# A change to a kernel

A Trainium2 kernel in raw Bass for eight cores. Each change is traced through the code before it is run; then its result is given, and at the end why.

## The inputs

From the reference program:

~~~python
kernel_name = 'mk_sandwich_d1_jaxref_1024_3f47c7'
~~~

The reference program's inputs, by name, type and shape, before any split over the cores:

~~~text
L0_attn_x: float32 [16, 2048, 1024]
L0_attn_Wq: float32 [1024, 1024]
L0_attn_Wk: float32 [1024, 1024]
L0_attn_Wv: float32 [1024, 1024]
L0_attn_Wo: float32 [1024, 1024]
L0_attn_W_gamma: float32 [16]
L0_attn_b_gamma: float32 [16]
L0_attn_W_lambda: float32 [16]
L0_attn_b_lambda: float32 [16]
L0_ffn_ln1_w: float32 [1024]
L0_ffn_ln1_b: float32 [1024]
L0_ffn_w1: float32 [4096, 1024]
L0_ffn_b1: float32 [4096]
L0_ffn_ln2_w: float32 [4096]
L0_ffn_ln2_b: float32 [4096]
L0_ffn_w2: float32 [1024, 4096]
L0_ffn_b2: float32 [1024]
~~~

## The kernel

This version passes the check below. Parts that the changes do not touch are left out, as marked.

~~~python
import numpy as np
import ml_dtypes
import concourse.bass as bass
import concourse.mybir as mybir
from concourse.bass_utils import run_bass_kernel_spmd
from contextlib import ExitStack
F32 = mybir.dt.float32
BF16 = mybir.dt.bfloat16
I16 = mybir.dt.int16
F16 = mybir.dt.float16
F8 = mybir.dt.float8e4
AF = mybir.ActivationFunctionType
ALU = mybir.AluOpType
AX = mybir.AxisListType
D = 1024
H = 16
DK = 64
HID = 4096
CH = 128
MAGIC = 1536.0
BIGM = 12582912.0
PAIR = 2
PT = PAIR * CH
class Lane:
    def __init__(self, eng):
        self.eng = eng
        self.sent = {}
        self.tail = None
    def done(self, inst, sem):
        inst.then_inc(sem, 1)
        self.sent[sem.name] = self.sent.get(sem.name, 0) + 1
        self.tail = (sem, self.sent[sem.name])
    def settle(self):
        if self.tail is not None:
            self.eng.wait_ge(self.tail[0], self.tail[1])
def build_program(n_seq, n_chunks):
    T = n_chunks * CH
    NTOK = n_seq * T
    NTT = n_seq * n_chunks
    NP = NTT // PAIR
    nc = bass.Bass("TRN2", target_bir_lowering=False)
    xd = nc.dram_tensor("x", [NTOK, D], F32, kind="ExternalInput").ap()
    wT_d = [nc.dram_tensor(nm, [D, D], F32, kind="ExternalInput").ap()
            for nm in ("wkT", "wqT", "wvT", "woT")]
    w1T_d = nc.dram_tensor("w1T", [D, HID], F32, kind="ExternalInput").ap()
    w2T_d = nc.dram_tensor("w2T", [HID, D], F32, kind="ExternalInput").ap()
    gl_d = nc.dram_tensor("gl", [4, H], F32, kind="ExternalInput").ap()
    ln_d = nc.dram_tensor("lnp", [4, HID], F32, kind="ExternalInput").ap()
    b1_d = nc.dram_tensor("b1", [1, HID], F32, kind="ExternalInput").ap()
    b2_d = nc.dram_tensor("b2", [1, D], F32, kind="ExternalInput").ap()
    identb_d = nc.dram_tensor("identb", [128, 128], BF16, kind="ExternalInput").ap()
    tri_d = nc.dram_tensor("tri", [128, 128], F32, kind="ExternalInput").ap()
    yd = nc.dram_tensor("y", [NTOK, D], F32, kind="ExternalOutput").ap()
    qw1_s = nc.dram_tensor("qw1s", [D, HID], F8, kind="Internal").ap()
    qw2_s = nc.dram_tensor("qw2s", [HID, D], F8, kind="Internal").ap()
    x2_d = nc.dram_tensor("x2s", [NTOK, D], F32, kind="Internal").ap()
    lt_d = nc.dram_tensor("lts", [NP, 32 * CH], F32, kind="Internal").ap()
    pt_d = nc.dram_tensor("pts", [NP, 2, 2, 8, CH], F32, kind="Internal").ap()
    es = ExitStack()
    def sb(name, shape, dt, stack=es):
        return stack.enter_context(nc.sbuf_tensor("s_" + name, shape, dt))
    def pt(stack, name, shape, dt=F32):
        return stack.enter_context(nc.psum_tensor(name, shape, dt))
    def sem(name):
        return es.enter_context(nc.semaphore("m_" + name))
# ... lines 66 to 73 left out
    QB = [pt(p1, "QBa", [128, 512]), pt(p1, "QBb", [128, 512])]
    AY = pt(p1, "AY", [128, 1024])
    KO = pt(p1, "KO", [128, 1024])
    TB = pt(p1, "TB", [128, 1024], BF16)
    DS = pt(p1, "DS", [128, 512])
    def sb1(name, shape, dt):
        return sb(name, shape, dt, p1)
    wsb = [sb1(n, [128, 8 * D], BF16) for n in ("wk", "wq", "wv", "wo")]
    wk_sb, wq_sb, wv_sb, wo_sb = wsb
    xnT = [sb1("xnT%d" % i, [128, 8 * PT], BF16) for i in range(3)]
    wst = [sb1("wst%d" % i, [128, 1024], F32) for i in range(6)]
    xin = [sb1("xin0", [128, D], F32), sb1("xin1", [128, D], F32)]
    ksq = sb1("ksq", [128, D], F32)
    wqo = [sb1("wqo%d" % i, [128, 1024], F8) for i in range(4)]
    Ktok = [sb1("Ktok%d" % i, [128, PAIR * D], BF16) for i in range(3)]
    Eb = [sb1("E%d" % i, [128, H * CH], F32) for i in range(3)]
    QV = [sb1("QV%d" % i, [128, 8 * 2 * PT], BF16) for i in range(2)]
    tri = sb1("tri", [128, 128], F32)
    w2x = sb1("w2x", [128, 64], F32)
    b2g = sb1("b2g", [128, 64], F32)
    glb = sb1("glb", [128, 4 * H], F32)
    xres = [sb1("xres0", [128, D], F32), sb1("xres1", [128, D], F32)]
    xn = [sb1("xn0", [128, D], BF16), sb1("xn1", [128, D], BF16)]
    Pb = [sb1("Pb%d" % i, [128, 8 * CH], F32) for i in range(2)]
    Qp = sb1("Qp", [128, 8 * CH], BF16)
    Ab = sb1("Ab", [128, H * CH], BF16)
    Vw = sb1("Vw", [128, D], BF16)
    Yfm = sb1("Yfm", [128, D], BF16)
    Sf = sb1("Sf", [128, 512], F32)
    Sbf = sb1("Sbf", [128, D], BF16)
    absacc = sb1("absacc", [128, 64], F32)
    wsum = sb1("wsum", [128, 2], F32)
    ltp = sb1("ltp", [32, 2 * CH], F32)
    ssq = sb1("ssq", [128, 64], F32)
    ksm = sb1("ksm", [128, 64], F32)
    lns = sb1("lns", [128, 32], F32)
    rnk = sb1("rnk", [128, 32], F32)
    kbar = sb1("kbar", [128, 32], F32)
    zg = sb1("zg", [128, 64], F32)
    lz = sb1("lz", [128, 64], F32)
    lr = sb1("lr", [128, 32], F32)
    rho = sb1("rho", [128, 32], F32)
    omr = sb1("omr", [128, 32], F32)
# ... lines 117 to 129 left out
    TP = [pt(p2, "TPa", [128, 1024], F16), pt(p2, "TPb", [128, 1024], F16)]
    def sb2(name, shape, dt):
        return sb(name, shape, dt, p2)
    w1r = sb2("w1r", [128, 8 * HID], F8)
    w2r = sb2("w2r", [128, 32 * D], F8)
    b1x = sb2("b1x", [128, HID], BF16)
    ln1w = sb2("ln1w", [128, D], F16)
# ... lines 137 to 152 left out
    gsq = sb2("gsq", [128, 2 * 4], F32)
    xq = sb2("xq", [128, 6 * D], F32)
    b2x = sb2("b2x", [128, D], F32)
    gel = [sb2("gel0", [128, HID], F16), sb2("gel1", [128, HID], F16)]
    qhfm = sb2("qhfm", [128, HID], BF16)
    fout = sb2("fout", [128, D], F32)
    junk = sb2("junk", [128, 1024], F16)
    p2.close()
    const_in = sem("const_in")
    glb_in = sem("glb_in")
    wst_in = [sem("wst_in%d" % i) for i in range(6)]
    fw_in = [sem("fw_in%d" % i) for i in range(6)]
    wqo_st = [sem("wqo_st%d" % i) for i in range(4)]
    x_in = [sem("x_in%d" % i) for i in range(2)]
    xres_in = [sem("xres_in%d" % i) for i in range(2)]
    x2_st = [sem("x2_st%d" % i) for i in range(2)]
    ltp_st = sem("ltp_st")
    e_in = [sem("e_in%d" % i) for i in range(3)]
    p_in = [sem("p_in%d" % i) for i in range(2)]
    rows_in = sem("rows_in")
    bias_in = sem("bias_in")
    w1_in = [sem("w1_in%d" % i) for i in range(4)]
    w2_in = [sem("w2_in%d" % i) for i in range(4)]
    xq_in = [sem("xq_in%d" % i) for i in range(6)]
    y_st = [sem("y_st%d" % i) for i in range(6)]
    vec_step = sem("vec_step")
    vec_const = sem("vec_const")
    wcast_v = sem("wcast_v")
    v_in = sem("v_in")
    nmr_in = sem("nmr_in")
    kred_done = sem("kred_done")
    gmax = sem("gmax")
    gz_ready = sem("gz_ready")
    lr_ready = sem("lr_ready")
    om_ready = sem("om_ready")
    bias_ready = sem("bias_ready")
    a_done = sem("a_done")
    t_free = sem("t_free")
    qp_ready = sem("qp_ready")
    sf_done = sem("sf_done")
    v_out = sem("v_out")
    fw_abs_v = sem("fw_abs_v")
    fw_q = sem("fw_q")
    wsum_ready = sem("wsum_ready")
    th_ready = sem("th_ready")
    act_step = sem("act_step")
    fw_abs_s = sem("fw_abs_s")
    wcast_s = sem("wcast_s")
    cen_ready = sem("cen_ready")
    xn_ready = sem("xn_ready")
    ksq_done = sem("ksq_done")
    k_out = sem("k_out")
    qv_out = sem("qv_out")
    yfm_out = sem("yfm_out")
    exp_done = sem("exp_done")
# ... lines 208 to 246 left out
    def fw_src(n):
        if n < 32:
            return w1T_d[(n // 4) * 128:(n // 4 + 1) * 128, (n % 4) * 1024:(n % 4 + 1) * 1024]
        return w2T_d[(n - 32) * 128:(n - 31) * 128, :]
    def fw_dst(n):
        if n < 32:
            return qw1_s[(n // 4) * 128:(n // 4 + 1) * 128, (n % 4) * 1024:(n % 4 + 1) * 1024]
        return qw2_s[(n - 32) * 128:(n - 31) * 128, :]
    sum_at = {c: list(range(5 * (c - 1), min(64, 5 * c))) for c in range(1, 14)}
    Q0, Q1 = 14, 29
    round_mid, round_end, clip_mid, clip_end = {}, {}, {}, {}
    for c in range(Q0, Q1 + 1):
        n = 4 * (c - Q0)
        round_mid[c] = list(range(max(0, n - 1), n + 2))
        round_end[c] = [n + 2] if c < Q1 else [n + 2, n + 3]
        clip_mid[c] = list(range(max(0, n - 2), n))
        clip_end[c] = [n, n + 1] if c < Q1 else list(range(n, n + 4))
    def summed_by_vector(n):
        return n % 4 == 0
    def carried(c):
        return c - c // n_chunks
    def xt_at(c):
        return c + 1 if c < 6 else 2 * c - 4
    def vw_at(c):
        return 7 + c + min(c, NTT - 6)
    stage = wst + [Eb[2]]
    def stage_tile(n):
        return stage[n % 6][:, 0:1024]
    def quad(ap, half, par):
        return ap[:, half * 1024:(half + 1) * 1024].rearrange(
            "p (j two t) -> p j two t", two=2, t=CH)[:, :, par, :]
    def row4(ap):
        return ap.rearrange("p (j t) -> p j t", t=CH)
    def sync_program():
        q = nc.sync
        q.dma_start(identb[:], identb_d).then_inc(const_in, 16)
        q.dma_start(tri[:], tri_d).then_inc(const_in, 16)
        q.dma_start(glb[:], gl_d.rearrange("a b -> (a b)").rearrange("(o n) -> o n", o=1)
                    .broadcast_to([128, 64])).then_inc(glb_in, 16)
        def load_x(c):
            if c >= 2:
                q.wait_ge(xn_ready, c - 1)
            q.dma_start(xin[c % 2][:], xd[c * CH:(c + 1) * CH, :]).then_inc(x_in[c % 2], 16)
        def load_w(lo, hi):
            for n in range(lo, hi):
                if n >= 6:
                    if n - 6 >= 24:
                        q.wait_ge(wcast_s, 12 + n - 6 - 23)
                    elif n % 2 == 0:
                        q.wait_ge(wcast_v, (n - 6) // 2 + 1)
                    else:
                        q.wait_ge(wcast_s, (n - 6) // 2 + 1)
                q.dma_start(stage_tile(n), wT_d[n // 8][(n % 8) * 128:(n % 8 + 1) * 128, :]
                            ).then_inc(wst_in[n % 6], 16)
        def store_gates(p):
            q.wait_ge(ltp_ready, p + 1)
            q.dma_start(lt_d[p].rearrange("(r t) -> r t", t=CH), ltp[:, 0:CH]).then_inc(ltp_st, 16)
            for i in range(2):
                q.dma_start(pt_d[p, i].rearrange("hp a t -> a hp t"),
                            ltp[i * 16:(i + 1) * 16, CH:2 * CH]).then_inc(ltp_st, 16)
            q.wait_ge(ltp_st, 48 * (p + 1))
        def spread_e(c):
            p, i = c // 2, c % 2
            if c >= 3:
                q.wait_ge(a_done, 4 * (c - 2))
                q.wait_ge(t_free, vw_at(c - 3))
            q.dma_start(Eb[c % 3][:], lt_d[p:p + 1, i * 16 * CH:(i + 1) * 16 * CH]
                        .broadcast_to([128, 16 * CH])).then_inc(e_in[c % 3], 16)
        def spread_p(c):
            p, i = c // 2, c % 2
            if c >= 2:
                q.wait_ge(qp_ready, carried(c - 2))
                q.wait_ge(sm_done, carried(c - 2))
            for hp in range(2):
                rows = pt_d[p, i, hp].rearrange("a t -> (a t)").rearrange("(o n) -> o n", o=1)
                q.dma_start(Pb[c % 2][hp * 64:(hp + 1) * 64, :],
                            rows.broadcast_to([64, 8 * CH])).then_inc(p_in[c % 2], 16)
        def load_fw(k):
            q.dma_start(wst[k % 6][:], fw_src(k % 64)).then_inc(fw_in[k % 6], 16)
        def next_tile(n):
            if summed_by_vector(n):
                q.wait_ge(fw_abs_v, n // 4 + 1)
            else:
                q.wait_ge(fw_abs_s, n - n // 4)
            load_fw(n + 6)
        def put_tile(n):
            q.wait_ge(fw_q, n + 1)
            q.dma_start(fw_dst(n), wqo[n % 4][:]).then_inc(wqo_st[n % 4], 16)
            if n + 6 < 64:
                load_fw(64 + n + 6)
        load_x(0)
        load_x(1)
        load_w(0, 6)
        load_x(2)
        load_w(6, 8)
        load_x(3)
        load_w(8, 16)
        load_x(4)
        load_w(16, 24)
        load_x(5)
# ... lines 347 to 355 left out
        def load_w2(j):
            q.dma_start(w2r[:, j * 8 * D:(j + 1) * 8 * D].rearrange("p (k n) -> p k n", k=8),
                        qw2_s[j * 1024:(j + 1) * 1024, :].rearrange("(k p) n -> p k n", p=128)
                        ).then_inc(w2_in[j], 16)
        def load_xq(c):
            q.dma_start(xq[:, (c % 6) * D:(c % 6 + 1) * D], x2_d[c * CH:(c + 1) * CH, :]
                        ).then_inc(xq_in[c % 6], 16)
        for c in range(NTT + 1):
            for n in sum_at.get(c - 1, []):
                next_tile(n)
            if 1 <= c and c + 8 < NTT:
                load_x(c + 8)
            if c < NTT:
                if c >= 2:
                    q.wait_ge(x2_st[c % 2], 16 * (c // 2))
                q.dma_start(xres[c % 2][:], xd[c * CH:(c + 1) * CH, :]).then_inc(xres_in[c % 2], 16)
            if c % 2 == 0 and c // 2 + 1 < NP:
                store_gates(c // 2 + 1)
            if c == 0:
                q.wait_ge(wcast_v, 12)
                q.wait_ge(wcast_s, 20)
            if c + 2 < NTT:
                spread_e(c + 2)
# ... lines 379 to 381 left out
            if c >= 1:
                q.wait_ge(x2_ready, c)
                q.dma_start(x2_d[(c - 1) * CH:c * CH, :], xres[(c - 1) % 2][:]
                            ).then_inc(x2_st[(c - 1) % 2], 16)
            for n in clip_end.get(c - 1, []):
                put_tile(n)
            if c + 2 < NTT:
                spread_p(c + 2)
            for n in clip_mid.get(c, []):
                put_tile(n)
            if c == NTT - 2:
                q.wait_ge(k_full, NTT)
                q.wait_ge(qv_full, 8 * NP)
                q.wait_ge(kred_done, NTT)
                for i in range(4):
                    q.wait_ge(wqo_st[i], 16 * 16)
                q.wait_ge(xn_ready, NTT)
                load_xq(0)
                for j in range(4):
                    q.dma_start(
                        w1r[:].rearrange("p (k n) -> p k n", k=8)[:, :, j * 1024:(j + 1) * 1024],
                        qw1_s.rearrange("(k p) n -> p k n", p=128)[:, :, j * 1024:(j + 1) * 1024]
                    ).then_inc(w1_in[j], 16)
                load_xq(1)
                load_w2(0)
                load_w2(1)
                load_xq(2)
        q.wait_ge(o_full, NTT)
# ... lines 410 to 423 left out
        for i in range(6):
            q.wait_ge(y_st[i], 16 * len(range(i, NTT, 6)))
    def gpsimd_program():
        q = nc.gpsimd
        L = Lane(q)
        def step(inst):
            L.done(inst, pool_step)
        def pow_in(c):
            q.wait_ge(v_in, c + 1)
            L.done(q.tensor_tensor(smi[c % 2][:, 1:2], smi[c % 2][:, 0:1], mhalf[:], ALU.pow), r_in)
        def mask(c):
            q.wait_ge(e_in[c % 3], 16 * (c // 3 + 1))
            L.done(q.affine_select(Eb[c % 3][:], Eb[c % 3][:], [[0, H], [1, CH]], ALU.is_ge, -1e30,
                                   base=0, channel_multiplier=-1), mask_done)
# ... lines 438 to 442 left out
        for c in range(NTT + 1):
            if c == NTT - 1:
                q.wait_ge(k_full, NTT)
                q.wait_ge(qv_full, 8 * NP)
                q.wait_ge(fw_q, 64)
                for (dst, row, width) in ((ln1w, 0, D), (ln1b, 1, D), (ln2w, 2, HID), (ln2b, 3, HID)):
                    q.dma_start(dst[:], ln_d[row:row + 1, 0:width].broadcast_to([128, width])
# ... lines 450 to 454 left out
            if c >= 1:
                q.wait_ge(v_out, c)
                L.done(q.tensor_tensor(smo[:, 1:2], smo[:, 0:1], mhalf[:], ALU.pow), r_out)
            if c % 2 and c + 1 < NTT:
                mask(c + 1)
            if c + 7 < NTT:
                pow_in(c + 7)
            if c % 2 and c + 2 < NTT:
                mask(c + 2)
        for c in range(NTT + 2):
# ... lines 465 to 473 left out
        for i in range(6):
            q.wait_ge(y_st[i], 16 * len(range(i, NTT, 6)))
    def tensor_program():
        e = nc.tensor
        tb = 0
        qn = 0
        def in_transposes(c):
            e.wait_ge(xn_ready, c + 1)
            if tb:
                e.wait_ge(t_free, tb)
            for kc in range(8):
                i = e.transpose(TB[:, kc * 128:(kc + 1) * 128], xn[c % 2][:, kc * 128:(kc + 1) * 128],
                                identb[:])
            i.then_inc(xT, 1)
        def k_proj(c):
            e.wait_ge(t_free, xt_at(c))
            if c:
                e.wait_ge(kred_done, min(c, 4))
            if c >= 5:
                e.wait_ge(x2_ready, c - 4)
            if c == 0:
                e.wait_ge(wcast_v, 4)
                e.wait_ge(wcast_s, 4)
            src = xnT[(c // 2) % 3]
            for eh in range(2):
                for kc in range(8):
                    lo = kc * PT + (c % 2) * 128
                    i = e.matmul(KO[:, eh * 512:(eh + 1) * 512], src[:, lo:lo + 128],
                                 wk_sb[:, kc * D + eh * 512:kc * D + (eh + 1) * 512],
                                 start=(kc == 0), stop=(kc == 7))
            i.then_inc(k_full, 1)
        def qv_proj(p, pc):
            if qn >= 2:
                e.wait_ge(qv_out, qn - 1)
            e.wait_ge(t_free, xt_at(2 * p + 1))
            if p == 0 and pc == 0:
                e.wait_ge(wcast_v, 12)
                e.wait_ge(wcast_s, 12)
            for qv in range(2):
                w = (wq_sb, wv_sb)[qv]
                for kc in range(8):
                    i = e.matmul(QB[qn % 2][:, qv * PT:(qv + 1) * PT],
                                 w[:, kc * D + pc * 128:kc * D + (pc + 1) * 128],
                                 xnT[p % 3][:, kc * PT:(kc + 1) * PT],
                                 start=(kc == 0), stop=(kc == 7))
            i.then_inc(qv_full, 1)
        def gates(p):
            e.wait_ge(lr_ready, p + 1)
            if p >= 2:
                e.wait_ge(sf_done, 2 * (p - 1))
            if p == 8:
                e.wait_ge(th_ready, 1)
            e.matmul(DS[:, 0:32], tri[:], lr[:], start=True, stop=True)
            e.matmul(DS[0:32, 64:64 + CH], lr[:], tri[:], start=True, stop=True).then_inc(gl_full, 1)
        def scores(c, half):
            base = (c % 2) * CH
            qv = QV[(c // 2) % 2]
            if half == 0:
                if c:
                    e.wait_ge(yfm_out, c)
                e.wait_ge(qv_out, 8 * (c // 2 + 1))
            else:
                e.wait_ge(a_done, 4 * c + 2)
            for j in range(4):
                for par in range(2):
                    pc = half * 4 + j
                    rows = slice(par * 64, (par + 1) * 64)
                    lo = pc * 2 * PT + base
                    i = e.matmul(AY[:, par * 512 + j * 128:par * 512 + (j + 1) * 128],
                                 qv[rows, lo + PT:lo + PT + CH], qv[rows, lo:lo + CH],
                                 start=True, stop=True)
            i.then_inc(s_full, 1)
        def v_transposes(c):
            qv = QV[(c // 2) % 2]
            e.wait_ge(qv_out, 8 * (c // 2 + 1))
            e.wait_ge(t_free, tb)
            for pc in range(8):
                lo = pc * 2 * PT + PT + (c % 2) * CH
                i = e.transpose(TB[:, pc * 128:(pc + 1) * 128], qv[:, lo:lo + CH], identb[:])
            i.then_inc(vt_full, 1)
        def state_update(c):
            kt = Ktok[(c // 2) % 3]
            e.wait_ge(t_free, vw_at(c))
            if c:
                e.wait_ge(sf_done, c)
            e.wait_ge(bias_ready, min(NP, c // 2 + 2))
            for h in range(H):
                hp, pc = h % 2, h // 2
                lo = (c % 2) * D + h * 64
                i = e.matmul(DS[hp * 64:(hp + 1) * 64, pc * 64:(pc + 1) * 64],
                             Vw[:, h * 64:(h + 1) * 64], kt[:, lo:lo + 64], start=True, stop=True)
            i.then_inc(ds_full, 1)
        def y_out_(c):
# ... lines 567 to 572 left out
            if not first:
                for pc in range(8):
                    e.matmul(AY[:, pc * 128:(pc + 1) * 128], Sbf[:, pc * 128:(pc + 1) * 128],
                             Qp[:, pc * 128:(pc + 1) * 128], start=(pc % 4 == 0), stop=False)
            for pc in range(8):
                for hp in range(2):
                    h = 2 * pc + hp
                    lo = (c % 2) * D + h * 64
                    i = e.matmul(AY[hp * 64:(hp + 1) * 64, pc * 128:(pc + 1) * 128],
                                 kt[:, lo:lo + 64], Ab[:, h * 128:(h + 1) * 128],
                                 start=first, stop=first or pc % 4 == 3)
            i.then_inc(y_full, 1)
        def o_proj(c):
            e.wait_ge(yfm_out, c + 1)
            if c == 0:
                e.wait_ge(wcast_s, 20)
            e.wait_ge(kred_done, min(NTT, c + 5))
            if c >= NTT - 4:
                e.wait_ge(x2_ready, c)
            for eh in range(2):
                for kc in range(8):
                    i = e.matmul(KO[:, eh * 512:(eh + 1) * 512], Yfm[:, kc * 128:(kc + 1) * 128],
                                 wo_sb[:, kc * D + eh * 512:kc * D + (eh + 1) * 512],
                                 start=(kc == 0), stop=(kc == 7))
            i.then_inc(o_full, 1)
        e.wait_ge(const_in, 2 * 16)
        for c in range(5):
            in_transposes(c)
            tb += 1
        k_proj(0)
        k_proj(1)
        in_transposes(5)
        tb += 1
        k_proj(2)
        gates(0)
        k_proj(3)
        for pc in range(8):
            qv_proj(0, pc)
            qn += 1
        for c in range(NTT):
            p, i = c // 2, c % 2
            v_transposes(c)
            tb += 1
            scores(c, 0)
            if p + 1 < NP:
                qv_proj(p + 1, 4 * i)
                qn += 1
            if i == 0 and p + 1 < NP:
                gates(p + 1)
            if p + 1 < NP:
                qv_proj(p + 1, 4 * i + 1)
                qn += 1
            scores(c, 1)
            if c + 4 < NTT:
                k_proj(c + 4)
            if c + 6 < NTT:
                in_transposes(c + 6)
                tb += 1
            state_update(c)
            y_out_(c)
            if p + 1 < NP:
                for k in range(2, 4):
                    qv_proj(p + 1, 4 * i + k)
                    qn += 1
            o_proj(c)
            if c == 13:
                e.wait_ge(wsum_ready, 1)
                e.wait_ge(sf_done, c + 1)
                e.matmul(DS[:, 0:2], ones[:], wsum[:], start=True, stop=True).then_inc(ws_full, 1)
        fills = 0
        def transposes(src, n0):
            if fills >= 2:
                e.wait_ge(t_out, fills - 1)
            for i8 in range(8):
                i = e.transpose(TP[fills % 2][:, i8 * 128:(i8 + 1) * 128],
                                src[:, n0 + i8 * 128:n0 + (i8 + 1) * 128], identh[:])
            i.then_inc(t_full, 1)
        e.wait_ge(qx_ready, 1)
        transposes(h1[0], 0)
        fills += 1
        def ffn1(c, j):
# ... lines 654 to 660 left out
            for half in range(2):
                for kc in range(8):
                    lo = kc * HID + j * 1024 + half * 512
                    i = e.matmul(F1[n % 2][:, half * 512:(half + 1) * 512],
                                 qxfm[c % 2][:, kc * 128:(kc + 1) * 128],
                                 w1r[:, lo:lo + 512], start=(kc == 0), stop=False)
                lo = j * 1024 + half * 512
                i = e.matmul(F1[n % 2][:, half * 512:(half + 1) * 512], dsc[c % 2][:],
# ... lines 669 to 704 left out
    def vector_program():
        e = nc.vector
        L = Lane(e)
        def step(inst):
            L.done(inst, vec_step)
        def moments(src, bns, mv):
            L.settle()
            step(e.bn_stats(bns[:, 0:6], src[:, 0:512]))
            step(e.bn_stats(bns[:, 6:12], src[:, 512:1024]))
            L.settle()
            step(e.bn_aggr(mv[:], bns[:]))
            L.settle()
        def ln_in_a(c):
            e.wait_ge(x_in[c % 2], 16 * (c // 2 + 1))
            if c >= 2:
                e.wait_ge(xn_ready, c - 1)
            moments(xin[c % 2], bns_i, mvi[c % 2])
            L.done(e.tensor_scalar(smi[c % 2][:, 0:1], mvi[c % 2][:, 1:2], 1e-5, None, ALU.add), v_in)
        def ln_in_b(c):
            e.wait_ge(r_in, c + 1)
            L.done(e.scalar_tensor_tensor(smi[c % 2][:, 2:3], mvi[c % 2][:, 0:1], -1.0,
                                          smi[c % 2][:, 1:2], ALU.mult, ALU.mult), nmr_in)
        def ln_out_a(c):
            e.wait_ge(o_full, c + 1)
            moments(KO, bns_o, mvo)
            L.done(e.tensor_scalar(smo[:, 0:1], mvo[:, 1:2], 1e-5, None, ALU.add), v_out)
        def ln_out_b(c):
            e.wait_ge(r_out, c + 1)
            e.wait_ge(xres_in[c % 2], 16 * (c // 2 + 1))
            L.done(e.scalar_tensor_tensor(xres[c % 2][:], KO[:], smo[:, 1:2], xres[c % 2][:],
                                          ALU.mult, ALU.add), x2_ready)
        def unload_xT(c):
            e.wait_ge(xT, c + 1)
            L.done(e.tensor_copy(
                xnT[(c // 2) % 3][:].rearrange("p (k t) -> p k t", k=8)
                [:, :, (c % 2) * 128:(c % 2 + 1) * 128],
                TB[:].rearrange("p (k t) -> p k t", k=8)), t_free)
        def cast_w(n):
            e.wait_ge(wst_in[n % 6], 16 * (n // 6 + 1))
            L.done(e.tensor_copy(wsb[n // 8][:, (n % 8) * D:(n % 8 + 1) * D], stage_tile(n)), wcast_v)
        def centre_w(n):
            col = absacc[:, n - 24:n - 23]
            e.wait_ge(wst_in[n % 6], 16 * (n // 6 + 1))
            step(e.tensor_reduce(col, stage_tile(n), AX.X, ALU.add))
            L.settle()
            L.done(e.tensor_scalar(col, col, -1.0 / D, None, ALU.mult), cen_ready)
        def k_reduce(c):
            lo = ((c // 2) % 2) * 32 + (c % 2) * 16
            e.wait_ge(k_out, c + 1)
            step(e.tensor_reduce(ssq[:, lo:lo + 16], ksq[:].rearrange("p (h j) -> p h j", j=DK),
                                 AX.X, ALU.add))
            L.done(e.tensor_reduce(ksm[:, lo:lo + 16], KO[:].rearrange("p (h j) -> p h j", j=DK),
                                   AX.X, ALU.add), kred_done)
        def gate_max(p):
            lo = (p % 2) * 32
            L.settle()
            L.done(e.tensor_scalar(ssq[:, lo:lo + 32], ssq[:, lo:lo + 32], 1e-24, None, ALU.max),
                   gmax)
        def gate_z(p):
            lo = (p % 2) * 32
            e.wait_ge(rn_ready, p + 1)
            step(e.scalar_tensor_tensor(kbar[:], ksm[:, lo:lo + 32], 1.0 / DK, rnk[:],
                                        ALU.mult, ALU.mult))
            L.settle()
# ... lines 769 to 772 left out
            L.settle()
            step(e.tensor_tensor(zg[:], zg[:], b2g[:], ALU.add))
            L.settle()
            L.done(e.tensor_scalar(zg[:], zg[:], 69.0, None, ALU.min), gz_ready)
        def gate_lr(p):
            e.wait_ge(glz_ready, p + 1)
            if p:
                e.wait_ge(gl_full, p)
                e.wait_ge(rho_ready, p)
            L.done(e.scalar_tensor_tensor(lr[:], lz[:, 0:32], -1.0, lz[:, 32:64],
                                          ALU.mult, ALU.subtract), lr_ready)
        def gate_om(p):
            e.wait_ge(rho_ready, p + 1)
            L.done(e.tensor_scalar(omr[:], rho[:], 1.0, -1e-30, ALU.subtract, ALU.min), om_ready)
        def gate_bias(p):
            e.wait_ge(lom_ready, p + 1)
            step(e.scalar_tensor_tensor(lom[:], lns[:], -0.5, lom[:], ALU.mult, ALU.add))
            e.wait_ge(ltp_ready, p + 1)
            if p >= 2:
                e.wait_ge(exp_done, 2 * (p - 1))
            L.settle()
            L.done(e.tensor_tensor(ebias[p % 2][:], lom[:], DS[:, 0:32], ALU.subtract), bias_ready)
        def decay_scores(c, half):
            e.wait_ge(s_full, 2 * c + half + 1)
            e.wait_ge(exp_done, c + 1)
            if c:
                e.wait_ge(y_full, c)
            for par in range(2):
                L.done(e.tensor_tensor(quad(Ab[:], half, par), row4(AY[:, par * 512:(par + 1) * 512]),
                                       quad(Eb[c % 3][:], half, par), ALU.mult), a_done)
        def weigh_v(c):
            e.wait_ge(vt_full, c + 1)
            if c:
                e.wait_ge(ds_full, c)
            L.done(e.tensor_tensor(
                Vw[:].rearrange("p (h j) -> p h j", j=DK), TB[:].rearrange("p (h j) -> p h j", j=DK),
                row4(Eb[c % 3][:])[:, :, CH - 1:CH].broadcast_to([128, H, DK]), ALU.mult), t_free)
        def scale_q(c):
            if c % n_chunks == 0:
                return
            e.wait_ge(p_in[c % 2], 32 * (c // 2 + 1))
            e.wait_ge(y_full, c)
            qq = QV[(c // 2) % 2][:].rearrange("p (a two t) -> p a two t", two=2, t=PT)[
                :, :, 0, (c % 2) * CH:(c % 2 + 1) * CH]
            L.done(e.tensor_tensor(row4(Qp[:]), qq, row4(Pb[c % 2][:]), ALU.mult), qp_ready)
        def shrink_state(c):
            if c % n_chunks == 0:
                return
            e.wait_ge(p_in[c % 2], 32 * (c // 2 + 1))
            e.wait_ge(sbf_done, c)
            L.settle()
            L.done(e.tensor_tensor(
                Sf[:].rearrange("p (a j) -> p a j", j=DK), Sf[:].rearrange("p (a j) -> p a j", j=DK),
                row4(Pb[c % 2][:])[:, :, CH - 1:CH].broadcast_to([128, 8, DK]), ALU.mult), sm_done)
        def add_state(c):
            e.wait_ge(ds_full, c + 1)
            if c % n_chunks == 0:
                if c:
                    e.wait_ge(sbf_done, c)
                L.done(e.tensor_copy(Sf[:], DS[:]), sf_done)
            else:
                L.settle()
                L.done(e.tensor_tensor(Sf[:], Sf[:], DS[:], ALU.add), sf_done)
        def sum_tile(n):
            e.wait_ge(fw_in[n % 6], 16 * (n // 6 + 1))
            L.done(e.tensor_reduce(absacc[:, n:n + 1], wst[n % 6][:], AX.X, ALU.add,
                                   apply_absolute_value=True), fw_abs_v)
        def quant_tile(n):
            k = 64 + n
            e.wait_ge(wr_ready, n + 1)
            L.settle()
            step(e.tensor_scalar(wst[k % 6][:], wst[k % 6][:], -BIGM, 1.0, ALU.add, ALU.min))
            if n >= 4:
                e.wait_ge(wqo_st[n % 4], 16 * (n // 4))
            L.settle()
            L.done(e.tensor_scalar(wqo[n % 4][:], wst[k % 6][:], -1.0, None, ALU.max, saturate=False), fw_q)
        def scale_of(src, s0, out, iw):
            step(e.tensor_reduce(s0[:, 0:1], src[:], AX.X, ALU.max, apply_absolute_value=True))
            L.settle()
            step(e.tensor_scalar(s0[:, 0:1], s0[:, 0:1], 1e-5, 1.0 / 127.0, ALU.max, ALU.mult))
            L.settle()
            step(e.reciprocal(s0[:, 1:2], s0[:, 0:1]))
            step(e.tensor_tensor(out, s0[:, 0:1], iswcol[:, iw:iw + 1], ALU.mult))
            L.settle()
        def norm_in_a(c):
            e.wait_ge(xq_in[c % 6], 16 * (c // 6 + 1))
            moments(xq[:, (c % 6) * D:(c % 6 + 1) * D], bns, mv1)
            L.done(e.tensor_scalar(sm1[:, 0:1], mv1[:, 1:2], 1.0 + 1e-5, 1e-10, ALU.mult, ALU.add),
                   v1_ready)
        def norm_in_b(c):
# ... lines 863 to 869 left out
            step(e.tensor_scalar(h[:], xq[:, (c % 6) * D:(c % 6 + 1) * D], sm1[:, 1:2],
                                 sm1[:, 2:3], ALU.mult, ALU.add))
            L.settle()
            step(e.tensor_tensor(h[:], h[:], ln1w[:], ALU.mult))
            L.settle()
            step(e.tensor_tensor(h[:], h[:], ln1b[:], ALU.add))
            L.settle()
            if c >= 2:
# ... lines 878 to 881 left out
            L.settle()
            step(e.tensor_scalar(dsc[c % 2][:], identb[:], sm1[:, 6:7], None, ALU.mult))
            L.done(e.tensor_scalar(h[:], h[:], sm1[:, 5:6], MAGIC, ALU.mult, ALU.add), qx_ready)
        def norm_hidden(c):
            g = gel[c % 2]
# ... lines 887 to 908 left out
            for half in range(2):
                L.done(e.tensor_scalar(g[:, half * 2048:(half + 1) * 2048],
                                       g[:, half * 2048:(half + 1) * 2048],
                                       sm2[:, 7:8], MAGIC, ALU.mult, ALU.add), qh_ready)
        def norm_out_a(c):
            e.wait_ge(f2_blk, 4 * (c + 1))
            L.settle()
            L.done(e.scalar_tensor_tensor(fout[:], F2[:], c2col[:, c % 2:c % 2 + 1], b2x[:],
                                          ALU.mult, ALU.add), f2_free)
            moments(fout, bns, mv3)
            L.done(e.tensor_scalar(sm3[:, 0:1], mv3[:, 1:2], 1e-5, None, ALU.add), v3_ready)
        def norm_out_b(c):
            xs = xq[:, (c % 6) * D:(c % 6 + 1) * D]
            e.wait_ge(r3_ready, c + 1)
            step(e.scalar_tensor_tensor(sm3[:, 2:3], mv3[:, 0:1], -1.0, sm3[:, 1:2],
                                        ALU.mult, ALU.mult))
            L.settle()
            step(e.tensor_scalar(fout[:], fout[:], sm3[:, 1:2], sm3[:, 2:3], ALU.mult, ALU.add))
            L.settle()
            L.done(e.tensor_tensor(xs, xs, fout[:], ALU.add), y_ready)
        step(e.memset(ones[:], 1.0))
        step(e.memset(mhalf[:], -0.5))
# ... lines 931 to 934 left out
        for cc in range(2):
            lo = cc * 16
            step(e.tensor_scalar(w2x[:, lo:lo + 16], glb[:, 0:16], -1.0, None, ALU.mult))
            step(e.tensor_scalar(b2g[:, lo:lo + 16], glb[:, 16:32], -1.0, None, ALU.mult))
            step(e.tensor_copy(w2x[:, 32 + lo:48 + lo], glb[:, 32:48]))
            step(e.tensor_copy(b2g[:, 32 + lo:48 + lo], glb[:, 48:64]))
        casts = {1: (0, 4), 2: (4, 8), 3: (8, 16), 4: (16, 24)}
        for c in range(5):
            ln_in_a(c)
            ln_in_b(c)
            unload_xT(c)
            for n in range(*casts.get(c, (0, 0)), 2):
                cast_w(n)
        k_reduce(0)
        k_reduce(1)
        ln_in_a(5)
        ln_in_b(5)
        gate_max(0)
        gate_z(0)
        gate_lr(0)
        gate_om(0)
        unload_xT(5)
        k_reduce(2)
        gate_bias(0)
        k_reduce(3)
        ln_in_a(6)
        ln_in_b(6)
        gate_max(1)
        gate_z(1)
        gate_lr(1)
        for c in range(NTT + 1):
            p, i = c // 2, c % 2
            gating = c < NTT and i == 0 and p + 1 < NP
            if c == NTT:
                e.wait_ge(rows_in, 5 * 16)
                e.wait_ge(xn_ready, NTT)
                for i in range(4):
                    e.wait_ge(wqo_st[i], 16 * 16)
                L.settle()
                step(e.tensor_copy(identh[:], identb[:]))
                norm_in_a(0)
                norm_in_b(0)
            nextgate = i == 1 and c + 4 < NTT
            if gating:
                gate_om(p + 1)
            if c >= 1:
                ln_out_a(c - 1)
            if c < NTT:
                decay_scores(c, 0)
            if c >= 1:
                ln_out_b(c - 1)
            if c < NTT:
                weigh_v(c)
                decay_scores(c, 1)
            if gating:
                gate_bias(p + 1)
            if c < NTT:
                scale_q(c)
                shrink_state(c)
            for n in clip_mid.get(c, []):
                quant_tile(n)
            if c == 0:
                for n in range(24, 32):
                    centre_w(n)
            if c + 6 < NTT:
                unload_xT(c + 6)
            if c < NTT:
                add_state(c)
            if c + 4 < NTT:
                k_reduce(c + 4)
                if i == 1:
                    gate_max(p + 2)
            if c + 7 < NTT:
                ln_in_a(c + 7)
            if nextgate:
                gate_z(p + 2)
            if c + 7 < NTT:
                ln_in_b(c + 7)
            if nextgate:
                gate_lr(p + 2)
            for n in clip_end.get(c, []):
                quant_tile(n)
            for n in sum_at.get(c, []):
                if summed_by_vector(n):
                    sum_tile(n)
            if c == 13:
                e.wait_ge(fw_abs_s, 48)
                L.settle()
                step(e.tensor_reduce(wsum[:, 0:1], absacc[:, 0:32], AX.X, ALU.add))
                L.done(e.tensor_reduce(wsum[:, 1:2], absacc[:, 32:64], AX.X, ALU.add), wsum_ready)
                e.wait_ge(ws_full, 1)
                step(e.tensor_scalar(iswcol[:], DS[:, 0:2], 1.0 / (D * HID), 1e-5, ALU.mult, ALU.max))
                L.settle()
                L.done(e.reciprocal(swcol[:], iswcol[:]), th_ready)
# ... lines 1029 to 1040 left out
    def scalar_program():
        e = nc.scalar
        L = Lane(e)
        def step(inst):
            L.done(inst, act_step)
        def ln_in_c(c):
            e.wait_ge(nmr_in, c + 1)
            if c >= 2:
                e.wait_ge(xT, c - 1)
            k = smi[c % 2]
            L.done(e.activation(xn[c % 2][:], xin[c % 2][:], AF.Identity, bias=k[:, 2:3],
                                scale=k[:, 1:2]), xn_ready)
        def cast_w(n):
            e.wait_ge(wst_in[n % 6], 16 * (n // 6 + 1))
            L.done(e.copy(wsb[n // 8][:, (n % 8) * D:(n % 8 + 1) * D], stage_tile(n)), wcast_s)
        def cast_centred(n):
            e.wait_ge(cen_ready, n - 23)
            L.done(e.activation(wsb[3][:, (n % 8) * D:(n % 8 + 1) * D], stage_tile(n), AF.Identity,
                                bias=absacc[:, n - 24:n - 23]), wcast_s)
        def unload_k(c):
            e.wait_ge(k_full, c + 1)
            if c:
                e.wait_ge(kred_done, c)
            if c >= 6:
                e.wait_ge(y_full, c - 4 - c % 2)
                e.wait_ge(ds_full, c - 4 - c % 2)
            L.done(e.activation(ksq[:], KO[:], AF.Square), ksq_done)
            L.done(e.copy(Ktok[(c // 2) % 3][:, (c % 2) * D:(c % 2 + 1) * D], KO[:]), k_out)
        def unload_qv(p, pc):
            n = 8 * p + pc
            e.wait_ge(qv_full, n + 1)
            if p >= 2:
                e.wait_ge(ds_full, 2 * (p - 1))
                e.wait_ge(qp_ready, carried(2 * p - 3))
            L.done(e.copy(QV[p % 2][:, pc * 2 * PT:(pc + 1) * 2 * PT], QB[n % 2][:]), qv_out)
        def sum_tile(n):
            e.wait_ge(fw_in[n % 6], 16 * (n // 6 + 1))
            w = wst[n % 6][:]
            L.done(e.activation(w, w, AF.Abs, accum_out=absacc[:, n:n + 1]), fw_abs_s)
        def round_tile(n):
            k = 64 + n
            e.wait_ge(fw_in[k % 6], 16 * (k // 6 + 1))
            w = wst[k % 6][:]
            L.done(e.activation(w, w, AF.Identity, bias=bigm[:],
                                scale=swcol[:, n // 32:n // 32 + 1]), wr_ready)
        def gate_norm(p):
            lo = (p % 2) * 32
            e.wait_ge(gmax, p + 1)
            if p:
                e.wait_ge(bias_ready, p)
            step(e.activation(lns[:], ssq[:, lo:lo + 32], AF.Ln))
            L.settle()
            L.done(e.activation(rnk[:], lns[:], AF.Exp, scale=-0.5), rn_ready)
        def gate_log(p):
            e.wait_ge(gz_ready, p + 1)
            step(e.activation(lz[:], zg[:], AF.Exp))
            L.settle()
            L.done(e.activation(lz[:], lz[:], AF.Ln, bias=ones[:, 0:1]), glz_ready)
        def gate_rho(p):
            e.wait_ge(lr_ready, p + 1)
            L.done(e.activation(rho[:], lr[:], AF.Exp), rho_ready)
        def gate_end(p):
            e.wait_ge(om_ready, p + 1)
            L.done(e.activation(lom[:], omr[:], AF.Ln, scale=-1.0), lom_ready)
            e.wait_ge(gl_full, p + 1)
            if p:
                e.wait_ge(ltp_st, 48 * p)
            step(e.copy(ltp[:, 0:CH], DS[0:32, 64:64 + CH]))
            L.done(e.activation(ltp[:, CH:2 * CH], DS[0:32, 64:64 + CH], AF.Exp), ltp_ready)
        def decay(c, half):
            p, i = c // 2, c % 2
            if half == 0:
                e.wait_ge(mask_done, c + 1)
                e.wait_ge(bias_ready, p + 1)
            for h in range(8 * half, 8 * half + 8):
                blk = Eb[c % 3][:, h * CH:(h + 1) * CH]
                k = e.activation(blk, blk, AF.Exp, bias=ebias[p % 2][:, i * 16 + h:i * 16 + h + 1])
            if half == 0:
                step(k)
            else:
                L.done(k, exp_done)
        def cast_state(c):
            e.wait_ge(sf_done, c + 1)
            for hp in range(2):
                i = e.copy(Sbf[hp * 64:(hp + 1) * 64, :].rearrange(
                    "p (a two j) -> p a two j", two=2, j=DK)[:, :, hp, :],
                    Sf[hp * 64:(hp + 1) * 64, :].rearrange("p (a j) -> p a j", j=DK))
                if hp == 0:
                    step(i)
                else:
                    L.done(i, sbf_done)
        def unload_y(c):
            e.wait_ge(y_full, c + 1)
            if c:
                e.wait_ge(o_full, c)
            L.done(e.copy(Yfm[:], AY[:]), yfm_out)
# ... lines 1137 to 1151 left out
        for pc in range(4):
# ... lines 1153 to 1156 left out
        for pc in range(4, 8):
# ... lines 1158 to 1210 left out
        def unload_t(dst, fill):
            e.wait_ge(t_full, fill)
            L.done(e.activation(dst, TP[(fill - 1) % 2][:], AF.Identity, bias=mmagic[:]), t_out)
# ... lines 1214 to 1226 left out
        def unload_h(d, b):
            if d > 0:
                e.wait_ge(f2_blk, 4 * (d - 1) + b + 1)
            unload_t(qhfm[:, b * 1024:(b + 1) * 1024], qh_fill[4 * d + b])
# ... lines 1231 to 1305 left out
~~~

## The check

Each version is built for the chip and then run in the instruction-level simulator with its race detector on. The run must end, and the outputs must be finite and agree with the reference within bounds. A version can fail by a data race, a semaphore race, a deadlock, NaN or inf, wrong values, a read of memory that it has not written, or a refusal by the build. The simulator fills memory that was never written with NaN and refuses most reads of bytes that still belong to an earlier tile. The race detector takes semaphore waits and drains, with what follows from them, as order. Queue order serves between TensorE's matmuls and transposes, except in the row-tile case below; on another engine it does not order a compute instruction's write after an earlier compute instruction's read, whatever the distance. It also counts as data races, when nothing orders them, two engines on one PSUM bank and 32-partition quadrant, reads included; two matmuls from different row tiles of one tiling mode into one bank and quadrant; and two Pool instructions in which different Q7 cores both read or both write the same 16 partitions, the cores being counted from each operand's start partition. A wait on an engine's compute instruction covers its earlier compute instructions. Most reads of SBUF or PSUM bytes last written under another tensor's name are refused, padding included.

## Change 1, to the kernel above

~~~diff
--- before.py
+++ after.py
@@ -84,7 +84,7 @@
     wst = [sb1("wst%d" % i, [128, 1024], F32) for i in range(6)]
     xin = [sb1("xin0", [128, D], F32), sb1("xin1", [128, D], F32)]
     ksq = sb1("ksq", [128, D], F32)
-    wqo = [sb1("wqo%d" % i, [128, 1024], F8) for i in range(4)]
+    wqo = [sb1("wqo%d" % i, [128, 1024], F8) for i in range(3)]
     Ktok = [sb1("Ktok%d" % i, [128, PAIR * D], BF16) for i in range(3)]
     Eb = [sb1("E%d" % i, [128, H * CH], F32) for i in range(3)]
     QV = [sb1("QV%d" % i, [128, 8 * 2 * PT], BF16) for i in range(2)]
@@ -101,6 +101,8 @@
     Yfm = sb1("Yfm", [128, D], BF16)
     Sf = sb1("Sf", [128, 512], F32)
     Sbf = sb1("Sbf", [128, D], BF16)
+    wks = sb1("wks", [128, 8 * 2 * H], BF16)
+    wkf = sb1("wkf", [128, 8 * H], F32)
     absacc = sb1("absacc", [128, 64], F32)
     wsum = sb1("wsum", [128, 2], F32)
     ltp = sb1("ltp", [32, 2 * CH], F32)
@@ -162,7 +164,7 @@
     glb_in = sem("glb_in")
     wst_in = [sem("wst_in%d" % i) for i in range(6)]
     fw_in = [sem("fw_in%d" % i) for i in range(6)]
-    wqo_st = [sem("wqo_st%d" % i) for i in range(4)]
+    wqo_st = [sem("wqo_st%d" % i) for i in range(3)]
     x_in = [sem("x_in%d" % i) for i in range(2)]
     xres_in = [sem("xres_in%d" % i) for i in range(2)]
     x2_st = [sem("x2_st%d" % i) for i in range(2)]
@@ -181,6 +183,9 @@
     v_in = sem("v_in")
     nmr_in = sem("nmr_in")
     kred_done = sem("kred_done")
+    wks_ready = sem("wks_ready")
+    ks_full = sem("ks_full")
+    ks_out = sem("ks_out")
     gmax = sem("gmax")
     gz_ready = sem("gz_ready")
     lr_ready = sem("lr_ready")
@@ -260,7 +265,8 @@
         round_mid[c] = list(range(max(0, n - 1), n + 2))
         round_end[c] = [n + 2] if c < Q1 else [n + 2, n + 3]
         clip_mid[c] = list(range(max(0, n - 2), n))
-        clip_end[c] = [n, n + 1] if c < Q1 else list(range(n, n + 4))
+        clip_end[c] = [n, n + 1] if c < Q1 else [n, n + 1, n + 2]
+    clip_mid[Q1 + 1] = [63]
     def summed_by_vector(n):
         return n % 4 == 0
     def carried(c):
@@ -270,6 +276,8 @@
     def vw_at(c):
         return 7 + c + min(c, NTT - 6)
     stage = wst + [Eb[2]]
+    def k_sum_bank(c):
+        return 0
     def stage_tile(n):
         return stage[n % 6][:, 0:1024]
     def quad(ap, half, par):
@@ -331,7 +339,7 @@
             load_fw(n + 6)
         def put_tile(n):
             q.wait_ge(fw_q, n + 1)
-            q.dma_start(fw_dst(n), wqo[n % 4][:]).then_inc(wqo_st[n % 4], 16)
+            q.dma_start(fw_dst(n), wqo[n % 3][:]).then_inc(wqo_st[n % 3], 16)
             if n + 6 < 64:
                 load_fw(64 + n + 6)
         load_x(0)
@@ -393,8 +401,8 @@
                 q.wait_ge(k_full, NTT)
                 q.wait_ge(qv_full, 8 * NP)
                 q.wait_ge(kred_done, NTT)
-                for i in range(4):
-                    q.wait_ge(wqo_st[i], 16 * 16)
+                for i in range(3):
+                    q.wait_ge(wqo_st[i], 16 * len(range(i, 64, 3)))
                 q.wait_ge(xn_ready, NTT)
                 load_xq(0)
                 for j in range(4):
@@ -488,7 +496,7 @@
         def k_proj(c):
             e.wait_ge(t_free, xt_at(c))
             if c:
-                e.wait_ge(kred_done, min(c, 4))
+                e.wait_ge(k_out, min(c, 4))
             if c >= 5:
                 e.wait_ge(x2_ready, c - 4)
             if c == 0:
@@ -502,11 +510,27 @@
                                  wk_sb[:, kc * D + eh * 512:kc * D + (eh + 1) * 512],
                                  start=(kc == 0), stop=(kc == 7))
             i.then_inc(k_full, 1)
+        def k_sums(c):
+            if qn >= 2:
+                e.wait_ge(qv_out, qn - 1)
+            if c == 0:
+                e.wait_ge(wks_ready, 1)
+            elif c < 4:
+                e.wait_ge(ks_out, c)
+            src = xnT[(c // 2) % 3]
+            for kc in range(8):
+                lo = kc * PT + (c % 2) * 128
+                i = e.matmul(QB[qn % 2][:, 0:2 * H], src[:, lo:lo + 128],
+                             wks[:, kc * 2 * H:(kc + 1) * 2 * H], start=(kc == 0), stop=(kc == 7))
+            i.then_inc(ks_full, 1)
         def qv_proj(p, pc):
             if qn >= 2:
                 e.wait_ge(qv_out, qn - 1)
             e.wait_ge(t_free, xt_at(2 * p + 1))
+            if p and pc % 4 == 2:
+                e.wait_ge(ks_out, min(NTT, 2 * (p - 1) + pc // 4 + 5))
             if p == 0 and pc == 0:
+                e.wait_ge(ks_out, 4)
                 e.wait_ge(wcast_v, 12)
                 e.wait_ge(wcast_s, 12)
             for qv in range(2):
@@ -586,7 +610,7 @@
             e.wait_ge(yfm_out, c + 1)
             if c == 0:
                 e.wait_ge(wcast_s, 20)
-            e.wait_ge(kred_done, min(NTT, c + 5))
+            e.wait_ge(k_out, min(NTT, c + 5))
             if c >= NTT - 4:
                 e.wait_ge(x2_ready, c)
             for eh in range(2):
@@ -600,12 +624,16 @@
             in_transposes(c)
             tb += 1
         k_proj(0)
+        k_sums(0)
         k_proj(1)
+        k_sums(1)
         in_transposes(5)
         tb += 1
         k_proj(2)
+        k_sums(2)
         gates(0)
         k_proj(3)
+        k_sums(3)
         for pc in range(8):
             qv_proj(0, pc)
             qn += 1
@@ -625,6 +653,7 @@
             scores(c, 1)
             if c + 4 < NTT:
                 k_proj(c + 4)
+                k_sums(c + 4)
             if c + 6 < NTT:
                 in_transposes(c + 6)
                 tb += 1
@@ -748,12 +777,31 @@
             step(e.tensor_reduce(col, stage_tile(n), AX.X, ALU.add))
             L.settle()
             L.done(e.tensor_scalar(col, col, -1.0 / D, None, ALU.mult), cen_ready)
+        def head_sums():
+            e.wait_ge(wcast_v, 4)
+            e.wait_ge(wcast_s, 4)
+            L.settle()
+            for kh in range(2):
+                step(e.tensor_reduce(wkf[:, kh * 64:(kh + 1) * 64],
+                                     wk_sb[:, kh * 4 * D:(kh + 1) * 4 * D].rearrange("p (h j) -> p h j", j=DK),
+                                     AX.X, ALU.add))
+            parts = wks[:].rearrange("p (k two h) -> p k two h", k=8, two=2)
+            sums = wkf[:].rearrange("p (k h) -> p k h", k=8)
+            L.settle()
+            step(e.tensor_copy(parts[:, :, 0, :], sums))
+            L.settle()
+            L.done(e.tensor_tensor(parts[:, :, 1, :], sums, parts[:, :, 0, :], ALU.subtract), wks_ready)
+        def k_means(c):
+            bank = QB[k_sum_bank(c)]
+            lo = ((c // 2) % 2) * 32 + (c % 2) * 16
+            e.wait_ge(ks_full, c + 1)
+            step(e.tensor_copy(ksm[:, lo:lo + 16], bank[:, 0:H]))
+            L.settle()
+            L.done(e.tensor_tensor(ksm[:, lo:lo + 16], ksm[:, lo:lo + 16], bank[:, H:2 * H], ALU.add), ks_out)
         def k_reduce(c):
             lo = ((c // 2) % 2) * 32 + (c % 2) * 16
-            e.wait_ge(k_out, c + 1)
-            step(e.tensor_reduce(ssq[:, lo:lo + 16], ksq[:].rearrange("p (h j) -> p h j", j=DK),
-                                 AX.X, ALU.add))
-            L.done(e.tensor_reduce(ksm[:, lo:lo + 16], KO[:].rearrange("p (h j) -> p h j", j=DK),
+            e.wait_ge(ksq_done, c + 1)
+            L.done(e.tensor_reduce(ssq[:, lo:lo + 16], ksq[:].rearrange("p (h j) -> p h j", j=DK),
                                    AX.X, ALU.add), kred_done)
         def gate_max(p):
             lo = (p % 2) * 32
@@ -842,10 +890,10 @@
             e.wait_ge(wr_ready, n + 1)
             L.settle()
             step(e.tensor_scalar(wst[k % 6][:], wst[k % 6][:], -BIGM, 1.0, ALU.add, ALU.min))
-            if n >= 4:
-                e.wait_ge(wqo_st[n % 4], 16 * (n // 4))
-            L.settle()
-            L.done(e.tensor_scalar(wqo[n % 4][:], wst[k % 6][:], -1.0, None, ALU.max, saturate=False), fw_q)
+            if n >= 3:
+                e.wait_ge(wqo_st[n % 3], 16 * (n // 3))
+            L.settle()
+            L.done(e.tensor_scalar(wqo[n % 3][:], wst[k % 6][:], -1.0, None, ALU.max, saturate=False), fw_q)
         def scale_of(src, s0, out, iw):
             step(e.tensor_reduce(s0[:, 0:1], src[:], AX.X, ALU.max, apply_absolute_value=True))
             L.settle()
@@ -945,7 +993,11 @@
             unload_xT(c)
             for n in range(*casts.get(c, (0, 0)), 2):
                 cast_w(n)
+            if c == 2:
+                head_sums()
+        k_means(0)
         k_reduce(0)
+        k_means(1)
         k_reduce(1)
         ln_in_a(5)
         ln_in_b(5)
@@ -954,8 +1006,10 @@
         gate_lr(0)
         gate_om(0)
         unload_xT(5)
+        k_means(2)
         k_reduce(2)
         gate_bias(0)
+        k_means(3)
         k_reduce(3)
         ln_in_a(6)
         ln_in_b(6)
@@ -968,8 +1022,8 @@
             if c == NTT:
                 e.wait_ge(rows_in, 5 * 16)
                 e.wait_ge(xn_ready, NTT)
-                for i in range(4):
-                    e.wait_ge(wqo_st[i], 16 * 16)
+                for i in range(3):
+                    e.wait_ge(wqo_st[i], 16 * len(range(i, 64, 3)))
                 L.settle()
                 step(e.tensor_copy(identh[:], identb[:]))
                 norm_in_a(0)
@@ -996,6 +1050,8 @@
             if c == 0:
                 for n in range(24, 32):
                     centre_w(n)
+            if c + 4 < NTT:
+                k_means(c + 4)
             if c + 6 < NTT:
                 unload_xT(c + 6)
             if c < NTT:
~~~

### Trace

1. The diff in order.
- `wqo` goes from 4 to 3 tiles of 1024 B. `wks` (BF16, 512 B) and `wkf` (F32, 512 B) appear after `Sbf`.
- `wqo_st` has 3 semaphores; `wks_ready`, `ks_full` and `ks_out` are new.
- `clip_end[29]` becomes [60, 61, 62] and `clip_mid[30] = [63]`.
- `k_sum_bank` returns 0; `put_tile` and `quant_tile` use `n % 3`; final waits use `len(range(i, 64, 3))`.
- `k_proj` and `o_proj` wait on `k_out` instead of `kred_done`.
- `k_sums` (TensorE) writes `QB[qn % 2][:, 0:32]`; `qv_proj` gains `ks_out` waits.
- `head_sums` and `k_means` (VectorE) are new. `k_reduce` loses its KO read and waits on `ksq_done`.

2. Space: -1024 B for `wqo`, +512 +512 B for the new tiles. The net change is zero. Tensors after `wkf` keep their offsets; `Ktok` through `Sbf` move down 1 KiB.

3. Does the writer's bank agree with `QB[k_sum_bank(c)]`, always `QB[0]`? The first four `k_sums` run with qn = 0, so bank 0. In loop trip c, qn starts at 8 + 4c and two `qv_proj` have run, so qn = 10 + 4c: 10 at c = 0, 50 at c = 10. With NTT = 32 (the schedule through c = 30 and `c == NTT - 2` fit that), the last is c = 27, qn = 118. All are even. `p + 1 < NP` holds for every c < NTT - 4, so no trip skips the two increments. The banks agree.

4. Is QB[0] free when `k_sums(c + 4)` writes? Its previous tenant is QV number 8 + 4c. `e.wait_ge(qv_out, qn - 1)` requires 9 + 4c, which includes that unload. Number 9 + 4c is in QB[1], another bank.

Then `qv_proj(p+1, 4i+2)` overwrites QB[0]. Its new wait is `2 * (p' - 1) + pc // 4 + 5` with p' = p + 1, so 2p + i + 5 = c + 5, exactly `k_means(c + 4)`. At c = 28 and 29 the minimum gives 32, the total. In the prologue `qv_proj(0, 0)` waits for 4, and `k_sums(1..3)` wait for 1, 2, 3. Writers and readers of QB[0] are ordered in both directions.

5. Operands of `k_sums`: stationary [128,128] BF16, moving [128,32] BF16, output [128,32] F32 in one bank. `start` on kc = 0 clears that bank's bits; no other group is open in it, since each QV group is complete. The PSUM page's rule about two open groups is not touched.

`k_means` has one PSUM input per instruction: the copy reads `bank[:, 0:H]`, the add reads `ksm` from SBUF and `bank[:, H:2*H]`. That respects the Trainium skill's PSUM limit of one PSUM tensor input. The settle between them orders the read after the write on VectorE.

6. `head_sums`: at c = 2 VectorE has cast n = 0, 2, 4, 6, so `wcast_v` is 4. `wcast_s` 4 means n = 1, 3, 5, 7. That is all of wk. Each half of `wk_sb` is 4096 columns, read as 64 groups of 64, giving (k h) order; `wkf` is 8 × 16 and `parts` 8 × 2 × 16. High plus residual BF16 parts give x·sum(wk) with about 2^-17 relative weight error, against an F32 reduction of KO before. Each read is preceded by a settle. The values agree.

Could `wcast_s` 4 block? The ScalarE prologue order is left out. The scalar casts must only precede its `ln_in_c(3)`, which waits on a VectorE step after `head_sums`; this cannot be settled from the printed lines.

7. Do the weakened KO waits leave a gap? ScalarE reads KO in Square then copy; `k_out` is on the copy and covers both. VectorE reads KO only in `ln_out_a/b`, and `k_proj(c)` for c >= 5 still waits `x2_ready` c - 4. For `o_proj(c)`, `k_out` c + 5 covers `k_proj(c + 4)`. KO is closed.

`ksq`: `k_reduce` waits `ksq_done` c + 1, and the next Square waits `kred_done` c. Ktok for `state_update(c)`: `o_proj(c - 1)` earlier on TensorE waited `k_out` c + 4; for c = 0, `k_proj(4)` waited 4. The read of Ktok stays ordered without the old chain.

8. `ksm`: `gate_max` begins with a settle on `k_reduce`, issued after `k_means`, and that wait covers the earlier ones, so `gate_z` reads finished values. Reuse of the half two pairs later follows the settle in `gate_z` after its `ksm` read. `xnT`: the overwrite by `unload_xT(c + 6)` waits `xT` from a transpose issued after the relevant `k_sums`.

9. Three `wqo` slots, trip c, n = 4(c - 14). `quant_tile(n - 1)` in `clip_mid` needs tile n - 4, which sync puts in trip c after `x2_ready` c; VectorE gave that earlier in trip c. `quant_tile(n + 1)` needs n - 2, from `clip_mid[c]`, put after `spread_p(c + 2)`, whose `qp_ready` and `sm_done` are already given. At c = 29, 62 needs 59: in `clip_mid[29]`. Tile 63 needs 60, put in sync trip 30 after `x2_ready` 30, and `quant_tile(63)` runs after `ln_out_b(29)` in VectorE trip 30. No cycle.

Put order at c = 30 is 60, 61, 62, then 63, before the `c == NTT - 2` waits of 22, 21, 21 stores. GpSimd's `fw_q` 64 at trip 31 is met in VectorE trip 30.

10. Can `k_means(c + 4)` stall the loop? It stands before `add_state(c)`. `k_sums` needs `scores(c, 1)` (`a_done`, given), `k_proj` (`x2_ready` c, given) and `qv_out` 9 + 4c. That unload of `4*i` formerly was required only after `y_out_`; now it must come before `state_update(c)`. The ScalarE loop is left out, so its place relative to `cast_state(c)` is not visible.

In the prologue, `k_means(2)` stands after `unload_xT(5)`, and `k_sums(2)` precedes `gates(0)`, as `k_means(2)` precedes `gate_bias(0)`. Consistent.

11. Phase-two tiles overlay phase-one bytes, and `Ktok` moved down 1 KiB toward `xq`. The early loads cover `xq` slots 0 to 2, after waits for `xn_ready`, `kred_done` and `wqo_st`. The tile list between `ln1w` and `gsq` is partly left out, so the margin cannot be formed.

12. Weighing: every printed order closes. The riskiest new access is the `k_sums` write to QB[0] between two QV tenants, closed by `e.wait_ge(qv_out, qn - 1)` before it and the `ks_out` wait of `pc % 4 == 2` after it. What remains is the unseen ScalarE order (a hang) and the shifted overlay (a race). The forecast is a pass.

Verdict before the run: it passes the check (chance of passing: 75 in 100).

### Result

The version passed the check. It also gave the right result on a Trainium2 chip.

## Why change 1 passed

A near version deadlocked:

~~~text
DeadlockException: Deadlock detected!
simulate(): machine quiescent with 5 timeline(s) still parked — deadlock:
  Core 0: DVE waits for SP, SP waits for DVE.
  Core 0: DVE is stuck at I-2485 (EventSemaphore, just before kernel.py:895): m_wqo_st0 (Sem114) is 320 and must be >= 336. SP I-21939 (DMACopy, kernel.py:341) would add 16, but comes 3 instructions after I-21936, where SP is stuck; 1 more instruction would add to it.
[cut]
~~~

From that version to this one:

~~~diff
--- before.py
+++ after.py
@@ -266,5 +266,6 @@
         round_end[c] = [n + 2] if c < Q1 else [n + 2, n + 3]
         clip_mid[c] = list(range(max(0, n - 2), n))
-        clip_end[c] = [n, n + 1] if c < Q1 else list(range(n, n + 4))
+        clip_end[c] = [n, n + 1] if c < Q1 else [n, n + 1, n + 2]
+    clip_mid[Q1 + 1] = [63]
     def summed_by_vector(n):
         return n % 4 == 0
~~~

The place most easily broken is the three-slot `wqo` ring at its end. `quant_tile(63)` reuses slot 0, so `e.wait_ge(wqo_st[n % 3], 16 * (n // 3))` asks for 336. That is 21 stores, tiles 0, 3, … 60. Tile 60 is quantised in `clip_end[29]`, and SP stores it only in its trip 30 (`clip_end.get(c - 1, [])`), behind `q.wait_ge(x2_ready, c)` with c = 30. VectorE gives that count in `ln_out_b(29)`, in its own trip 30.

The near version kept 63 in `clip_end[29]`. VectorE then waits in trip 29 for a store that SP issues only after `ln_out_b(29)` in VectorE's trip 30. The message shows this: `m_wqo_st0` is 320 (20 stores) and must be 336; I-21939 would add 16, and SP is stuck three instructions earlier at I-21936. That is likely the `x2_ready` wait, since the `x2_d` store and the `fw_q` wait fit between.

The passing version has `clip_mid[Q1 + 1] = [63]`. `quant_tile(63)` then follows `ln_out_b(29)` in trip 30, and SP can store 60. The rule, that a wait must not need a store queued behind the waiter's own later increment, follows from the code, and the message confirms it.

The trace in hindsight. The forecast was right. Step 9 decided it: it traced "63 needs 60" to SP's trip 30 and placed `quant_tile(63)` after `ln_out_b(29)`; its store counts 22, 21, 21 recount correctly.

Step 8 is false where it says `gate_max` "begins with a settle on `k_reduce`". In the prologue `ln_in_b(5)` stands before `gate_max(0)` and `ln_in_b(6)` before `gate_max(1)`, so `L.tail` is their `nmr_in`. That later wait still covers `k_means`; only in the loop is `k_reduce` the tail.

Steps 6, 10 and 11 left the ScalarE order and the phase-two overlay open because of left-out lines. The pass settles the ScalarE hang and the overlay race for this version; the separately reported correct chip run adds a right result there.

To carry over. When a ring of buffers is cut, check for each last tile which store frees its slot, and that the storing queue does not first wait for something the reusing engine does later in its own program.
